# A change to a kernel

A Trainium2 kernel in raw Bass. Each change is traced through the code before it is run; then its result is given, and at the end why.

## The inputs

The reference program's inputs, by name, type and shape:

~~~text
L0_attn_query: float32 [16, 1024, 512]
L0_attn_key_param: float32 [1, 32, 512]
L0_attn_Wq: float32 [512, 512]
L0_attn_bq: float32 [512]
L0_attn_Wk: float32 [512, 512]
L0_attn_bk: float32 [512]
L0_attn_Wv: float32 [512, 512]
L0_attn_bv: float32 [512]
L0_attn_Wo: float32 [512, 512]
L0_attn_bo: float32 [512]
L0_ffn_Win: float32 [512, 64]
L0_ffn_bin_: float32 [64]
L0_ffn_W1: float32 [64, 16]
L0_ffn_b1: float32 [64, 16]
L0_ffn_W2: float32 [64, 16]
L0_ffn_b2: float32 [64]
L0_ffn_Wout: float32 [64, 512]
L0_ffn_bout: float32 [512]
~~~

## The kernel

This version passes the check below. Parts that the changes do not touch are left out, as marked.

~~~python
from contextlib import ExitStack
import concourse.bass as bass
from concourse import mybir
F32 = mybir.dt.float32
F32R = mybir.dt.float32r
BF16 = mybir.dt.bfloat16
I32 = mybir.dt.int32
ALU = mybir.AluOpType
ACT = mybir.ActivationFunctionType
AX = mybir.AxisListType
P = 128
GROUP = 4
UNROLL = 16
LOWEST = -3.0e38
EPS = 1e-5
LAG_X = 0
LAG_SCORE = 1
LAG_SIDE = 2
LAG_STEP = 3
LAG_COUNT = 4
LAG_CHECK = 8
LAG_PROB = 9
LAG_VALUE = 24
LAG_WO = 25
LAG_NORM1 = 26
LAG_Y = 27
LAG_YT = 28
LAG_S = 29
LAG_HINGE = 32
LAG_OUT = 36
LAG_NORM2 = 37
LAG_FINAL = 38
FILL = 3
def build_kernel(nc, query, key_param, Wq, bq, Wk, bk, Wv, bv, Wo, bo,
                 Win, bin_, W1, b1, W2, b2, Wout, bout, out):
    B, L, D = query.shape
    S = key_param.shape[1]
    M, INNER = W1.shape
    HD = Wq.shape[1]
    E = 32
    H = HD // E
    C = D // P
    TILES = B * L // P
    KH = M * INNER // P
    HPC = P // S
    SCALE = 1.0 / float(E) ** 0.5
    TOP = 8
    assert D == HD == H * S == 512 and E == S == 32 and M * 2 == P and TILES % UNROLL == 0
    HALF = L // H
# ... lines 50 to 53 left out
    with ExitStack() as ctx:
        def sb(name, shape, dt=F32):
            return ctx.enter_context(nc.sbuf_tensor(name, shape, dt))
        def sem(name):
            return ctx.enter_context(nc.semaphore(name))
        XR, RR, YR, OR, UR, HR = 2, 2, 16, 2, 8, 2
        x_sb = sb("x_sb", [P, XR, D])
        xr_sb = sb("xr_sb", [P, RR, D])
        xT_hi = sb("xT_hi", [P, C, P], F32R)
        xT_lo = sb("xT_lo", [P, C, P], F32R)
# ... lines 64 to 69 left out
        above = sb("above", [P, D])
        side = sb("side", [P, D], BF16)
# ... lines 72 to 84 left out
        oT_hi = sb("oT_hi", [P, C, P], F32R)
        oT_lo = sb("oT_lo", [P, C, P], F32R)
# ... lines 87 to 93 left out
        y_sb = sb("y_sb", [P, YR, D])
        yT = sb("yT", [P, C, P])
        s_sb = sb("s_sb", [P, 2, GROUP * P])
        hinge = sb("hinge", [P, HR, GROUP * P])
# ... lines 98 to 106 left out
        A_hi = sb("A_hi", [P, C, D], F32R)
        A_lo = sb("A_lo", [P, C, D], F32R)
        Wo_hi = sb("Wo_hi", [P, C, D], F32R)
        Wo_lo = sb("Wo_lo", [P, C, D], F32R)
        V_blk = sb("V_blk", [P, H, P])
        bias_rows = sb("bias_rows", [P, D], F32R)
        pick_c = sb("pick_c", [P, P], F32R)
        pick_bo = sb("pick_bo", [P, P], F32R)
        WinD = sb("WinD", [P, C, 2, M])
        WoutD = sb("WoutD", [P, D])
        bout_bc = sb("bout_bc", [P, D])
        bin2 = sb("bin2", [P, 1])
        w1c = sb("w1c", [P, KH])
        b1c = sb("b1c", [P, KH])
        w2c = sb("w2c", [P, KH])
        b2c = sb("b2c", [P, 1])
        ident = sb("ident", [P, P])
# ... lines 124 to 129 left out
        rest = cum[:].rearrange("p h k -> p (h k)").rearrange("p (a s) -> p a s", s=S)
        ranked = top8[:].rearrange("p h k -> p (h k)").rearrange("p (a s) -> p a s", s=S)
        ones_s = sb("ones_s", [P, S])
        tau_some = sb("tau_some", [P, HPC])
        Wk_sb, Wv_sb, Wq_sb, Wo_sb = (y_sb[:, n * C:(n + 1) * C, :] for n in range(4))
        A_f, WqT = (u_flat[:, n * C * D:(n + 1) * C * D].rearrange("p (c n) -> p c n", c=C) for n in range(2))
        kp_sb, c_full, bo_row, bv_row = (
            hinge[0:S, 0, :], hinge[0:1, 1, :], s_sb[0:1, 0, :], s_sb[0:1, 1, :])
        K_blk = acc[:, 0, :].rearrange("p (c n) -> p c n", c=C)
        bk_c = sb("bk_c", [P, C])
        bq_c = sb("bq_c", [P, C])
        ones_row = sb("ones_row", [1, P])
        kpT4, keysT4 = (r.rearrange("p (c n) -> p c n", c=C) for r in (acc[:, 1, :], o_sb[:, 0, :]))
        banks = [ctx.enter_context(nc.psum_tensor(f"bank{i}", [P, 512], F32)) for i in range(8)]
        xT_ps, z_ps, uT_ps, v_ps, o_ps, ys_ps, f_ps = (
            banks[0], [banks[1], banks[2]], banks[3], banks[4], banks[5], banks[6], banks[7])
        s_x = [sem(f"s_x{i}") for i in range(XR)]
        s_store = [sem(f"s_store{i}") for i in range(OR)]
        s_xT, s_xhi, s_xlo = sem("s_xT"), sem("s_xhi"), sem("s_xlo")
        s_score, s_top, s_cum, s_cand, s_tau = sem("s_score"), sem("s_top"), sem("s_cum"), sem("s_cand"), sem("s_tau")
        s_u1, s_above, s_side, s_sums, s_sumc, s_twice, s_inv, s_step = (
            sem("s_u1"), sem("s_above"), sem("s_side"), sem("s_sums"), sem("s_sumc"), sem("s_twice"),
            sem("s_inv"), sem("s_step"))
        s_count2 = sem("s_count2")
        s_differs, s_opens, s_openr, s_checked = (
            sem("s_differs"), sem("s_opens"), sem("s_openr"), sem("s_checked"))
        s_u, s_uT, s_p, s_v, s_ohi, s_olo, s_o = (
            sem("s_u"), sem("s_uT"), sem("s_p"), sem("s_v"), sem("s_ohi"), sem("s_olo"), sem("s_o"))
        s_xr = [sem(f"s_xr{i}") for i in range(RR)]
        s_r1, s_mean1, s_var1, s_ve1, s_rstd1, s_shift1 = (
            sem("s_r1"), sem("s_mean1"), sem("s_var1"), sem("s_ve1"), sem("s_rstd1"), sem("s_shift1"))
        s_y, s_yb, s_yT, s_yTc, s_s = sem("s_y"), sem("s_yb"), sem("s_yT"), sem("s_yTc"), sem("s_s")
        s_sc = sem("s_sc")
        s_hinge, s_acc = sem("s_hinge"), sem("s_acc")
        s_f, s_r2, s_mean2, s_var2 = sem("s_f"), sem("s_r2"), sem("s_mean2"), sem("s_var2")
        s_foldc, s_folds = sem("s_foldc"), sem("s_folds")
        s_ve2, s_rstd2, s_shift2, s_final = sem("s_ve2"), sem("s_rstd2"), sem("s_shift2"), sem("s_final")
        s_const, s_wload, s_smm, s_sev, s_ready = (
            sem("s_const"), sem("s_wload"), sem("s_smm"), sem("s_sev"), sem("s_ready"))
        s_zero, s_blk, s_c = sem("s_zero"), sem("s_blk"), sem("s_c")
        block = ctx.enter_context(nc.Block())
        SLOTS = TILES + FILL * UNROLL
        def slots(eng, slot, head=FILL, total=SLOTS):
            for turn in range(head):
                for j in range(UNROLL):
                    slot(turn, j)
            with eng.Fori(head, TILES // UNROLL) as turn:
                for j in range(UNROLL):
                    slot(turn, j)
            for turn in range(TILES // UNROLL, total // UNROLL):
                for j in range(UNROLL):
                    slot(turn, j)
        def in_range(turn, j, lag):
            return not isinstance(turn, int) or 0 <= turn * UNROLL + j - lag < TILES
        def so_far(turn, j, lag):
            n = turn * UNROLL + j - lag + 1
            return min(max(n, 0), TILES) if isinstance(n, int) else n
        def pair_place(turn, i):
            return (turn + i // UNROLL) % 2 * (H * C * P)
        def turns_of(turn, j, lag, ring):
            return turn * (UNROLL // ring) + (j - lag) // ring
        def batches(turn, j, half):
            lead = j - LAG_PROB
            if lead % GROUP < 2 and in_range(turn, j, LAG_PROB):
                yield lead - lead % GROUP, 2 * (lead % GROUP) + half
        def u_of(i):
            return u_sb[:, i // GROUP % 2, :, i % GROUP, :]
        def by_head(row):
            return row.rearrange("p (h s) -> p h s", h=H)
        def group_of(turn, i):
            return turn * (UNROLL // GROUP) + i // GROUP
        WLOADS = 23
        FILLS = 14 + S
        CONSTS = FILLS + 6
        @block.sync
        def _(sp):
            loads = [
                (kp_sb, key_param[0]),
                (Wk_sb, Wk.rearrange("(c p) n -> p c n", p=P)),
                (bk_c[:], bk.rearrange("(c p) -> p c", p=P)),
                (Wv_sb, Wv.rearrange("(c p) n -> p c n", p=P)),
                (bv_row, bv.rearrange("(a d) -> a d", a=1)),
                (Wq_sb, Wq.rearrange("(c p) n -> p c n", p=P)),
                (bq_c[:], bq.rearrange("(c p) -> p c", p=P)),
                (Wo_sb, Wo.rearrange("(c p) n -> p c n", p=P)),
                (bo_row, bo.rearrange("(a d) -> a d", a=1)),
                (WinD[:, :, 0, :], Win.rearrange("(c p) m -> p c m", p=P)),
                (WinD[:, :, 1, :], Win.rearrange("(c p) m -> p c m", p=P)),
                (bout_bc[:], bout.rearrange("(a d) -> a d", a=1).broadcast_to([P, D])),
                (b2c[0:M, :], b2.rearrange("(m a) -> m a", a=1)),
            ]
            for j in range(2):
                half = slice(j * M, (j + 1) * M)
                loads += [
                    (WoutD[half, :], Wout),
                    (bin2[half, :], bin_.rearrange("(m a) -> m a", a=1)),
                    (w1c[half, :], W1[:, j * KH:(j + 1) * KH]),
                    (b1c[half, :], b1[:, j * KH:(j + 1) * KH]),
                    (w2c[half, :], W2[:, j * KH:(j + 1) * KH]),
                ]
            sp.wait_ge(s_zero, 1)
            for dst, src in loads:
                sp.dma_start(dst, src, allow_slow_non_contiguous=True).then_inc(s_wload, 16)
            assert len(loads) == WLOADS
            LAG_STORE = LAG_FINAL + 2
            def slot(turn, j):
                base = turn * UNROLL
                if in_range(turn, j, 0):
                    tile = x_tiles[turn, j]
                    if not isinstance(turn, int) or base + j >= XR:
                        sp.wait_ge(s_xT, base + j - XR + 1)
                    sp.dma_start(x_sb[:, j % XR, :], tile).then_inc(s_x[j % XR], 16)
                if in_range(turn, j, LAG_NORM1):
                    i = j - LAG_NORM1
                    halves = [x_rows[turn + i // H, i % H, half] for half in range(2)]
                    if not isinstance(turn, int) or base + i >= RR:
                        sp.wait_ge(s_r1, base + i - RR + 1)
                    for half in range(2):
                        sp.dma_start(xr_sb[half * HALF:(half + 1) * HALF, i % RR, :], halves[half]).then_inc(s_xr[i % RR], 16)
                if in_range(turn, j, LAG_STORE):
                    i = j - LAG_STORE
                    halves = [out_rows[turn + i // H, i % H, half] for half in range(2)]
                    sp.wait_ge(s_final, base + i + 1)
                    for half in (1, 0):
                        sp.dma_start(halves[half], o_sb[half * HALF:(half + 1) * HALF, i % OR, :]).then_inc(
                                         s_store[i % OR], 16)
            slots(sp, slot)
            for r in range(OR):
                sp.wait_ge(s_store[r], 32 * (TILES // OR))
        @block.gpsimd
        def _(pool):
            nc.gpsimd.memset(b2c[:], 0.0).then_inc(s_zero, 1)
            nc.gpsimd.memset(ident[:], 0.0).then_inc(s_const, 1)
            nc.gpsimd.memset(go_on[:], 1.0).then_inc(s_const, 1)
            nc.gpsimd.memset(ones_s[:], 1.0).then_inc(s_const, 1)
            nc.gpsimd.memset(K_blk, 0.0).then_inc(s_const, 1)
            nc.gpsimd.memset(V_blk[:], 0.0).then_inc(s_const, 1)
            nc.gpsimd.memset(bias_rows[:].bitcast(F32), 0.0).then_inc(s_const, 1)
            nc.gpsimd.memset(pick_c[:].bitcast(F32), 0.0).then_inc(s_const, 1)
            nc.gpsimd.memset(pick_bo[:].bitcast(F32), 0.0).then_inc(s_const, 1)
            nc.gpsimd.memset(ones_row[:], 1.0).then_inc(s_const, 1)
            nc.gpsimd.memset(minus_half[:], -0.5).then_inc(s_const, 1)
            nc.gpsimd.memset(eps[:], EPS).then_inc(s_const, 1)
            nc.gpsimd.memset(per_row[:], -1.0 / D).then_inc(s_const, 1)
            nc.gpsimd.memset(per_row_sq[:], -1.0 / D ** 1.5).then_inc(s_const, 1)
            for k in range(S):
                nc.gpsimd.memset(rank_inv[:, k:k + 1], 1.0 / (k + 1)).then_inc(s_const, 1)
            nc.gpsimd.memset(ones_col[:], 1.0).then_inc(s_const, 1)
            pool.wait_ge(s_const, FILLS)
            nc.gpsimd.memset(go_on[:, :, 0:1], 0.0).then_inc(s_const, 1)
            for n, (pick, row) in enumerate(((pick_c, 0), (pick_c, E), (pick_bo, 2 * E), (pick_bo, 3 * E))):
                pool.wait_ge(s_const, FILLS + 1 + n)
                nc.gpsimd.memset(pick[row:row + 1, :].bitcast(F32), 1.0).then_inc(s_const, 1)
            pool.wait_ge(s_const, FILLS + 5)
            nc.gpsimd.affine_select(out=ident[:], in_=ident[:], compare_op=ALU.not_equal, fill=1.0,
                                    base=0, pattern=[[-1, P]], channel_multiplier=1).then_inc(s_const, 1)
            pool.wait_ge(s_wload, 16 * WLOADS)
            pool.wait_ge(s_const, CONSTS)
            def mean(t0, par, s_rows, total, s_mean, minus_mean, shift_sq, s_shift):
                if not isinstance(t0, int) or t0 >= 3:
                    pool.wait_ge(s_shift, t0 - 2)
                pool.wait_ge(s_rows, t0)
                nc.gpsimd.tensor_tensor(shift_sq[:, par:par + 1], total[:, par:par + 1], per_row_sq[:],
                                        ALU.mult).then_inc(s_mean, 1)
                nc.gpsimd.tensor_tensor(minus_mean[:, par:par + 1], total[:, par:par + 1], per_row[:],
                                        ALU.mult).then_inc(s_mean, 1)
            def norm(t0, par, s_var, var, s_ve, ve, s_mean, minus_mean, s_rstd, rstd, s_shift, shift, s_used):
                if not isinstance(t0, int) or t0 >= 2:
                    pool.wait_ge(s_rstd, t0 - 1)
                pool.wait_ge(s_var, t0)
                nc.gpsimd.tensor_tensor(ve[:], var[:, par:par + 1], eps[:], ALU.add).then_inc(s_ve, 1)
                if not isinstance(t0, int) or t0 >= 3:
                    pool.wait_ge(s_used, t0 - 2)
                    pool.wait_ge(s_shift, t0 - 2)
                pool.wait_ge(s_ve, t0)
                nc.gpsimd.tensor_tensor(rstd[:, par:par + 1], ve[:], minus_half[:], ALU.pow).then_inc(s_rstd, 1)
                pool.wait_ge(s_mean, 2 * t0)
                pool.wait_ge(s_rstd, t0)
                nc.gpsimd.tensor_tensor(shift[:, par:par + 1], minus_mean[:, par:par + 1], rstd[:, par:par + 1],
                                        ALU.mult).then_inc(s_shift, 1)
            def fold(s_in, t1, row, s_out):
                halves = by_head(row[:]).rearrange("p h (a s) -> p h a s", a=2)
                pool.wait_ge(s_in, t1)
                nc.gpsimd.tensor_tensor(halves[:, :, 0, :], halves[:, :, 0, :], halves[:, :, 1, :],
                                        ALU.add).then_inc(s_out, 1)
            def slot(turn, j):
                base = turn * UNROLL
# ... lines 317 to 321 left out
                    i = j - LAG_FINAL
                    norm(base + i + 1, i % 2, s_var2, var2, s_ve2, ve2, s_mean2, minus_mean2, s_rstd2, rstd2,
                         s_shift2, shift2, s_final)
                if in_range(turn, j, LAG_NORM1):
                    i = j - LAG_NORM1
                    mean(base + i + 1, i % 2, s_r1, sum1, s_mean1, minus_mean1, shift_sq1, s_shift1)
                if in_range(turn, j, LAG_SIDE):
                    i = j - LAG_SIDE
                    fold(s_side, base + i + 1, side, s_foldc)
                    fold(s_above, base + i + 1, above, s_folds)
                if in_range(turn, j, LAG_NORM2):
                    i = j - LAG_NORM2
                    mean(base + i + 1, i % 2, s_r2, sum2, s_mean2, minus_mean2, shift_sq2, s_shift2)
                if in_range(turn, j, LAG_YT):
                    i = j - LAG_YT
                    pool.wait_ge(s_yT, base + i + 1)
                    nc.gpsimd.tensor_tensor(y_sb[:, i % YR, :], y_sb[:, i % YR, :], bout_bc[:],
                                            ALU.add).then_inc(s_yb, 1)
            slots(pool, slot)
        STEPS = ([("kpT", c) for c in range(C)] + [("keysT", c) for c in range(C)] + [("V", 0)]
                 + [("WqT", c) for c in range(C)] + [("c", 0)] + [("A", c) for c in range(C)])
        def done(name):
            return max(i for i, (n, _) in enumerate(STEPS) if n == name) + 1
        @block.tensor
        def _(pe):
            pe.wait_ge(s_wload, 16 * WLOADS)
            pe.wait_ge(s_const, CONSTS)
            for n, (name, c) in enumerate(STEPS):
                ps = banks[n % 8]
                if n >= 8:
                    pe.wait_ge(s_sev, n - 7)
                here = slice(c * P, (c + 1) * P)
                if name == "kpT":
                    mm = nc.tensor.transpose(ps[:, 0:S], kp_sb[:, here], ident[0:S, 0:S])
                elif name == "keysT":
                    if c == 0:
                        pe.wait_ge(s_sev, done("kpT"))
                    for d in range(C):
                        mm = nc.tensor.matmul(ps[:, 0:P], Wk_sb[:, d, here], kpT4[:, d, :],
                                              start=(d == 0), stop=(d == C - 1))
                elif name == "V":
                    pe.wait_ge(s_sev, done("keysT"))
                    for d in range(C):
                        nc.tensor.matmul(ps[:], keysT4[:, d, :], Wv_sb[:, d, :], start=(d == 0), stop=False)
                    mm = nc.tensor.matmul(ps[:], ones_row[:], bv_row, start=False, stop=True)
                elif name == "WqT":
                    for d in range(C):
                        mm = nc.tensor.transpose(ps[:, d * P:(d + 1) * P], Wq_sb[:, d, here], ident[:])
                elif name == "c":
                    pe.wait_ge(s_blk, C)
                    for k in range(C):
                        mm = nc.tensor.matmul(ps[0:1, k * P:(k + 1) * P], bq_c[:, k:k + 1], K_blk[:, k, :],
                                              start=True, stop=True)
                else:
                    if c == 0:
                        pe.wait_ge(s_sev, done("WqT"))
                    for k in range(C):
                        mm = nc.tensor.matmul(ps[:, k * P:(k + 1) * P], WqT[:, k, here], K_blk[:, k, :],
                                              start=True, stop=True)
                mm.then_inc(s_smm, 1)
            pe.wait_ge(s_ready, 4)
            pe.wait_ge(s_c, 4)
            pe.wait_ge(s_sev, len(STEPS))
            def three_pass(ps, hi, lo, w_hi, w_lo):
                for c in range(C):
                    nc.tensor.matmul(ps[:], hi[:, c, :], w_hi[:, c, :], start=False, stop=False)
                    nc.tensor.matmul(ps[:], hi[:, c, :], w_lo[:, c, :], start=False, stop=False)
                    mm = nc.tensor.matmul(ps[:], lo[:, c, :], w_hi[:, c, :], start=False, stop=(c == C - 1))
                return mm
            def probabilities(turn, j, half):
                for lead, b in batches(turn, j, half):
                    base = turn * UNROLL
                    if b == 0:
                        pe.wait_ge(s_checked, group_of(turn, lead) + 1)
                    if not isinstance(turn, int) or base + lead + b >= 1:
                        pe.wait_ge(s_p, base + lead + b)
                    for a in range(HPC):
                        mm = nc.tensor.transpose(
                            uT_ps[:, a * P:(a + 1) * P],
                            u_sb[:, lead // GROUP % 2, HPC * b + a].rearrange("p g s -> p (g s)"), ident[:])
                    mm.then_inc(s_uT, 1)
            def slot(turn, j):
                base = turn * UNROLL
                if in_range(turn, j, LAG_SCORE):
                    i = j - LAG_SCORE
                    pe.wait_ge(s_xhi, base + i + 1)
                    pe.wait_ge(s_xlo, base + i + 1)
                    if not isinstance(turn, int) or base + i >= 2:
                        pe.wait_ge(s_u1, base + i - 1)
                    z = z_ps[i % 2]
                    nc.tensor.matmul(z[:], pick_c[:], bias_rows[:], start=True, stop=False)
                    three_pass(z, xT_hi, xT_lo, A_hi, A_lo).then_inc(s_score, 1)
                lead = j - LAG_CHECK
                if lead % GROUP == 0 and in_range(turn, j, LAG_CHECK):
                    pe.wait_ge(s_differs, group_of(turn, lead) + 1)
                    if not isinstance(turn, int) or base + lead > 0:
                        pe.wait_ge(s_p, base + lead)
                    nc.tensor.matmul(uT_ps[0:1, 0:GROUP], ones_col[:], differs[:], start=True,
                                     stop=True).then_inc(s_opens, 1)
                if in_range(turn, j, LAG_X):
                    i = j - LAG_X
                    pe.wait_ge(s_x[i % XR], 16 * (turns_of(turn, j, LAG_X, XR) + 1))
                    if not isinstance(turn, int) or base + i >= 1:
                        pe.wait_ge(s_xhi, base + i)
                        pe.wait_ge(s_xlo, base + i)
                    for c in range(C):
                        mm = nc.tensor.transpose(xT_ps[:, c * P:(c + 1) * P], x_sb[:, i % XR, c * P:(c + 1) * P],
                                                 ident[:])
                    mm.then_inc(s_xT, 1)
                if in_range(turn, j, LAG_YT):
                    i = j - LAG_YT
                    pe.wait_ge(s_y, base + i + 1)
                    if not isinstance(turn, int) or base + i >= 1:
                        pe.wait_ge(s_sc, base + i)
                    for c in range(C):
                        mm = nc.tensor.transpose(ys_ps[:, c * P:(c + 1) * P], y_sb[:, i % YR, c * P:(c + 1) * P],
                                                 ident[:])
                    mm.then_inc(s_yT, 1)
                probabilities(turn, j, 0)
                if in_range(turn, j, LAG_WO):
                    i = j - LAG_WO
                    pe.wait_ge(s_ohi, base + i + 1)
                    pe.wait_ge(s_olo, base + i + 1)
                    if not isinstance(turn, int) or base + i >= 1:
                        pe.wait_ge(s_r1, base + i)
                    nc.tensor.matmul(o_ps[:], pick_bo[:], bias_rows[:], start=True, stop=False)
                    three_pass(o_ps, oT_hi, oT_lo, Wo_hi, Wo_lo).then_inc(s_o, 1)
                if in_range(turn, j, LAG_VALUE):
                    i = j - LAG_VALUE
                    if i % UNROLL == 0:
                        pe.wait_ge(s_p, base + i + UNROLL)
                    if not isinstance(turn, int) or base + i >= 1:
                        pe.wait_ge(s_olo, base + i)
                    nc.tensor.matmul(v_ps[:], V_blk[:, i % H, :],
                                     pT[:, bass.ds(pair_place(turn, i) + i % H * C * P, C * P)],
                                     start=True, stop=True).then_inc(s_v, 1)
                if in_range(turn, j, LAG_YT):
                    i = j - LAG_YT
                    pe.wait_ge(s_yTc, base + i + 1)
                    for c in range(C):
                        mm = nc.tensor.matmul(ys_ps[:, 0:P], WinD[:, c, :, :].rearrange("p a m -> p (a m)"),
                                              yT[:, c, :], start=(c == 0), stop=(c == C - 1))
                    mm.then_inc(s_s, 1)
                probabilities(turn, j, 1)
                if in_range(turn, j, LAG_OUT):
                    i = j - LAG_OUT
                    if i % GROUP == 0:
                        pe.wait_ge(s_acc, (group_of(turn, i) + 1) * KH)
                    if not isinstance(turn, int) or base + i >= 1:
                        pe.wait_ge(s_r2, base + i)
                    q = i % GROUP
                    nc.tensor.matmul(f_ps[:], acc[:, (i // GROUP) % 2, q * P:(q + 1) * P], WoutD[:],
                                     start=True, stop=True).then_inc(s_f, 1)
            slots(pe, slot)
        @block.scalar
        def _(act):
            for n, (name, c) in enumerate(STEPS):
                ps = banks[n % 8]
                act.wait_ge(s_smm, n + 1)
                if name == "kpT":
                    for a in range(HPC):
                        cp = nc.scalar.copy(kpT4[:, c, a * S:(a + 1) * S], ps[:, 0:S])
                    cp.then_inc(s_sev, 1)
                elif name == "keysT":
                    nc.scalar.activation(keysT4[:, c, :], ps[:, 0:P], ACT.Identity,
                                         bias=bk_c[:, c:c + 1]).then_inc(s_sev, 1)
                elif name == "V":
                    act.wait_ge(s_const, CONSTS)
                    for a in range(HPC):
                        rows = slice(a * S, (a + 1) * S)
# ... lines 492 to 499 left out
            def probabilities(turn, j, half):
                for lead, b in batches(turn, j, half):
                    base = turn * UNROLL
                    jc, h0 = (lead // GROUP) % C, HPC * b
                    act.wait_ge(s_uT, base + lead + b + 1)
                    if not isinstance(turn, int) or base + lead >= 2 * UNROLL:
                        act.wait_ge(s_v, base + (lead - lead % UNROLL) - 2 * UNROLL + h0 + HPC)
                    place = pT[:, bass.ds(pair_place(turn, lead) + h0 * C * P, HPC * C * P)]
                    nc.scalar.activation(place.rearrange("p (a c n) -> p a c n", a=HPC, c=C)[:, :, jc, :],
                                         uT_ps[:].rearrange("p (a n) -> p a n", a=HPC),
                                         ACT.Relu).then_inc(s_p, 1)
            def square(turn, j, lag, s_mean, s_before, n_before, shift_sq, s_ve, var, s_var):
                i = j - lag
                t0 = turn * UNROLL + i + 1
                act.wait_ge(s_mean, 2 * t0)
                if not isinstance(t0, int) or t0 >= 3:
                    act.wait_ge(s_ve, t0 - 2)
                if not isinstance(n_before, int) or n_before > 0:
                    act.wait_ge(s_before, n_before)
                nc.scalar.activation(unread[:], y_sb[:, i % YR, :], ACT.Square,
                                     bias=shift_sq[:, i % 2:i % 2 + 1], scale=1.0 / D ** 0.5,
                                     accum_out=var[:, i % 2:i % 2 + 1]).then_inc(s_var, 1)
            def make_hinge(turn, j, half):
                i = j - LAG_HINGE
                lead = i - i % GROUP
                if not in_range(turn, 0, -lead):
                    return
                base, g, k = turn * UNROLL, group_of(turn, lead), 2 * (i % GROUP) + half
                if k == 0:
                    act.wait_ge(s_sc, base + lead + GROUP)
                if not isinstance(turn, int) or base + lead > 0 or k >= HR:
                    act.wait_ge(s_acc, g * KH + k - HR + 1)
                nc.scalar.activation(hinge[:, k % HR, :], s_sb[:, (lead // GROUP) % 2, :], ACT.Relu,
                                     bias=b1c[:, k:k + 1], scale=w1c[:, k:k + 1]).then_inc(s_hinge, 1)
            def slot(turn, j):
                base = turn * UNROLL
                if in_range(turn, j, LAG_WO):
                    i = j - LAG_WO
                    act.wait_ge(s_v, base + i + 1)
                    if not isinstance(turn, int) or base + i >= 1:
                        act.wait_ge(s_o, base + i)
                    nc.scalar.copy(oT_hi[:].rearrange("p c n -> p (c n)"), v_ps[:]).then_inc(s_ohi, 1)
                if in_range(turn, j, LAG_S):
                    i = j - LAG_S
                    par, q = (i // GROUP) % 2, i % GROUP
                    act.wait_ge(s_s, base + i + 1)
                    if not isinstance(turn, int) or base + i >= 2 * GROUP:
                        act.wait_ge(s_hinge, (group_of(turn, i) - 1) * KH)
                    nc.scalar.activation(s_sb[:, par, q * P:(q + 1) * P], ys_ps[:, 0:P], ACT.Identity,
                                         bias=bin2[:]).then_inc(s_sc, 1)
                if in_range(turn, j, LAG_FINAL):
                    i = j - LAG_FINAL
                    act.wait_ge(s_shift2, base + i + 1)
                    if not isinstance(turn, int) or base + i >= OR:
                        act.wait_ge(s_store[i % OR], 32 * turns_of(turn, j, LAG_FINAL, OR))
                    nc.scalar.activation(o_sb[:, i % OR, :], y_sb[:, i % YR, :], ACT.Identity,
                                         bias=shift2[:, i % 2:i % 2 + 1], scale=rstd2[:, i % 2:i % 2 + 1]
                                         ).then_inc(s_final, 1)
                if in_range(turn, j, LAG_Y):
                    i = j - LAG_Y
                    act.wait_ge(s_shift1, base + i + 1)
                    nc.scalar.activation(y_sb[:, i % YR, :], y_sb[:, i % YR, :], ACT.Identity,
                                         bias=shift1[:, i % 2:i % 2 + 1], scale=rstd1[:, i % 2:i % 2 + 1]
                                         ).then_inc(s_y, 1)
                if in_range(turn, j, LAG_COUNT):
                    i = j - LAG_COUNT
                    act.wait_ge(s_u, base + i + 1)
                    if (not isinstance(turn, int) or base + i >= UR) and i % GROUP == 0:
                        act.wait_ge(s_differs, group_of(turn, i) - 1)
                    if not isinstance(turn, int) or base + i >= 1:
                        act.wait_ge(s_count2, base + i)
                    for s_var, lag in ((s_var1, LAG_NORM1), (s_var2, LAG_NORM2)):
                        squares = so_far(turn, j - 1, lag)
# ... lines 573 to 589 left out
                if in_range(turn, j, LAG_SIDE):
# ... lines 591 to 595 left out
                    if (not isinstance(turn, int) or base + i >= UR) and i % GROUP == 0:
                        act.wait_ge(s_differs, group_of(turn, i) - 1)
                    nc.scalar.activation(side[:], u_raw[:, i % 2, :], ACT.Sign,
                                         accum_out=count1[:, i % UR:i % UR + 1]).then_inc(s_side, 1)
                    nc.scalar.activation(above[:], u_raw[:, i % 2, :], ACT.Relu).then_inc(s_above, 1)
                if in_range(turn, j, LAG_NORM1):
                    square(turn, j, LAG_NORM1, s_mean1, s_count2, so_far(turn, j, LAG_COUNT), shift_sq1, s_ve1,
# ... lines 603 to 611 left out
        def _(dve):
            dve.wait_ge(s_const, CONSTS)
            dve.wait_ge(s_sev, done("keysT"))
            for c in range(C):
                for a in range(HPC):
                    rows = slice(a * S, (a + 1) * S)
                    cp = nc.vector.tensor_copy(K_blk[rows, c, rows], keysT4[rows, c, 0:S])
                cp.then_inc(s_blk, 1)
            for n, (full, row, ready) in enumerate(((bo_row, 2 * E, 0), (c_full, 0, done("c")))):
                if ready:
                    dve.wait_ge(s_sev, ready)
                nc.vector.tensor_copy(bias_rows[row:row + 1, :], full).then_inc(s_c, 1)
                dve.wait_ge(s_c, 2 * n + 1)
                nc.vector.tensor_tensor(bias_rows[row + E:row + E + 1, :], full,
                                        bias_rows[row:row + 1, :].bitcast(F32), ALU.subtract).then_inc(s_c, 1)
            for n, (full, hi, lo, ready) in enumerate(((Wo_sb, Wo_hi, Wo_lo, 0), (A_f, A_hi, A_lo, done("A")))):
                if ready:
                    dve.wait_ge(s_sev, ready)
                nc.vector.tensor_copy(hi[:], full).then_inc(s_ready, 1)
                dve.wait_ge(s_ready, 2 * n + 1)
                nc.vector.tensor_tensor(lo[:], full, hi[:].bitcast(F32), ALU.subtract).then_inc(s_ready, 1)
            def spread(row):
                return row.unsqueeze(2).broadcast_to([P, H, S])
            def sort_tile(par, q):
                with dve.Fori(0, H // HPC) as quarter:
                    block = u_flat[:, bass.ds(quarter * (HPC * GROUP * S) + par * (H * GROUP * S), HPC * GROUP * S)]
# ... lines 638 to 659 left out
            def residual(t1, ps, s_prod, other, s_other, n_other, rows, total, s_mean, s_rows):
                dve.wait_ge(s_prod, t1)
                dve.wait_ge(s_other, n_other)
                if not isinstance(t1, int) or t1 >= 3:
                    dve.wait_ge(s_mean, 2 * t1 - 4)
                nc.vector.scalar_tensor_tensor(rows, ps[:], 0.0, other, ALU.add, ALU.add,
                                               accum_out=total).then_inc(s_rows, 1)
            def lower_half(row):
                return by_head(row[:])[:, :, 0:S // 2]
            def slot(turn, j):
# ... lines 670 to 687 left out
                if in_range(turn, j, LAG_STEP):
                    t1 = base + (j - LAG_STEP) + 1
                    dve.wait_ge(s_foldc, t1)
                    nc.vector.tensor_reduce(sum_side[:], lower_half(side), AX.X, ALU.add).then_inc(s_sumc, 1)
                    dve.wait_ge(s_folds, t1)
                    nc.vector.tensor_reduce(sum_above[:], lower_half(above), AX.X, ALU.add).then_inc(s_sums, 1)
                    dve.wait_ge(s_sumc, t1)
                    nc.vector.tensor_scalar(twice[:], sum_side[:], float(S), 2.0, ALU.add, ALU.max).then_inc(s_twice, 1)
                if in_range(turn, j, LAG_NORM1):
                    i = j - LAG_NORM1
                    if not isinstance(turn, int) or base + i >= YR:
                        dve.wait_ge(s_final, base + i - YR + 1)
                    residual(base + i + 1, o_ps, s_o, xr_sb[:, i % RR, :], s_xr[i % RR],
                             32 * (turns_of(turn, j, LAG_NORM1, RR) + 1), y_sb[:, i % YR, :],
                             sum1[:, i % 2:i % 2 + 1], s_mean1, s_r1)
                if in_range(turn, j, LAG_STEP):
                    t1 = base + (j - LAG_STEP) + 1
                    dve.wait_ge(s_twice, t1)
                    nc.vector.reciprocal(twice_inv[:], twice[:]).then_inc(s_inv, 1)
                if in_range(turn, j, LAG_NORM2):
# ... lines 708 to 716 left out
                if in_range(turn, j, LAG_STEP):
# ... lines 718 to 721 left out
                    nc.vector.scalar_tensor_tensor(u_of(i), spread(step[:]), -2.0, by_head(u_raw[:, i % 2, :]),
                                                   ALU.mult, ALU.add).then_inc(s_u, 1)
                if in_range(turn, j, LAG_SCORE) and not isinstance(turn, int):
                    dve.wait_ge(s_score, base + (j - LAG_SCORE) + 1)
# ... lines 726 to 791 left out
_INS = ['query', 'key_param', 'Wq', 'bq', 'Wk', 'bk', 'Wv', 'bv', 'Wo', 'bo']
_FFN = ['Win', 'bin_', 'W1', 'b1', 'W2', 'b2', 'Wout', 'bout']
_NAMES = ['L0_attn_' + n for n in _INS] + ['L0_ffn_' + n for n in _FFN]
_OUTS = [((16, 1024, 512), 'float32')]
def kernel(**inputs):
# ... lines 797 to 802 left out
    for name in _NAMES:
        a = _np.ascontiguousarray(inputs[name])
        arrays[f"in_{name}_dram"] = a
        args.append(nc.dram_tensor(f"in_{name}_dram", a.shape, _mybir.dt.from_np(a.dtype), kind="ExternalInput").ap())
    for i, (shape, dtype) in enumerate(_OUTS):
        dt = _mybir.dt.from_np(_np.dtype(dtype))
        args.append(nc.dram_tensor(f"out_{i}_dram", shape, dt, kind="ExternalOutput").ap())
# ... lines 810 to 814 left out
~~~

## The check

Each version is built for the chip and then run in the instruction-level simulator with its race detector on. The run must end, and the outputs must be finite and agree with the reference within bounds. A version can fail by a data race, a semaphore race, a deadlock, NaN or inf, wrong values, a read of memory that it has not written, or a refusal by the build. The simulator fills memory that was never written with NaN and refuses most reads of bytes that still belong to an earlier tile.

## Change 1, to the kernel above

~~~diff
--- before.py
+++ after.py
@@ -20,16 +20,18 @@
 LAG_COUNT = 4
 LAG_CHECK = 8
 LAG_PROB = 9
+LAG_XB = 25
 LAG_VALUE = 24
 LAG_WO = 25
 LAG_NORM1 = 26
 LAG_Y = 27
 LAG_YT = 28
 LAG_S = 29
-LAG_HINGE = 32
-LAG_OUT = 36
-LAG_NORM2 = 37
-LAG_FINAL = 38
+LAG_SC = 30
+LAG_HINGE = 33
+LAG_OUT = 37
+LAG_NORM2 = 38
+LAG_FINAL = 39
 FILL = 3
 def build_kernel(nc, query, key_param, Wq, bq, Wk, bk, Wv, bv, Wo, bo,
                  Win, bin_, W1, b1, W2, b2, Wout, bout, out):
@@ -111,8 +113,9 @@
         V_blk = sb("V_blk", [P, H, P])
         bias_rows = sb("bias_rows", [P, D], F32R)
         pick_c = sb("pick_c", [P, P], F32R)
-        pick_bo = sb("pick_bo", [P, P], F32R)
-        WinD = sb("WinD", [P, C, 2, M])
+        bo_bc = sb("bo_bc", [P, D])
+        Win_sb = sb("Win_sb", [P, C, M])
+        s_rows = sb("s_rows", [P, 2, M])
         WoutD = sb("WoutD", [P, D])
         bout_bc = sb("bout_bc", [P, D])
         bin2 = sb("bin2", [P, 1])
@@ -133,12 +136,12 @@
         tau_some = sb("tau_some", [P, HPC])
         Wk_sb, Wv_sb, Wq_sb, Wo_sb = (y_sb[:, n * C:(n + 1) * C, :] for n in range(4))
         A_f, WqT = (u_flat[:, n * C * D:(n + 1) * C * D].rearrange("p (c n) -> p c n", c=C) for n in range(2))
-        kp_sb, c_full, bo_row, bv_row = (
-            hinge[0:S, 0, :], hinge[0:1, 1, :], s_sb[0:1, 0, :], s_sb[0:1, 1, :])
+        kp_sb, c_full, bv_row = (
+            hinge[0:S, 0, :], hinge[0:1, 1, :], s_sb[0:1, 1, :])
         K_blk = acc[:, 0, :].rearrange("p (c n) -> p c n", c=C)
         bk_c = sb("bk_c", [P, C])
         bq_c = sb("bq_c", [P, C])
-        ones_row = sb("ones_row", [1, P])
+        ones_row = above[0:1, 0:P]
         kpT4, keysT4 = (r.rearrange("p (c n) -> p c n", c=C) for r in (acc[:, 1, :], o_sb[:, 0, :]))
         banks = [ctx.enter_context(nc.psum_tensor(f"bank{i}", [P, 512], F32)) for i in range(8)]
         xT_ps, z_ps, uT_ps, v_ps, o_ps, ys_ps, f_ps = (
@@ -158,8 +161,9 @@
         s_xr = [sem(f"s_xr{i}") for i in range(RR)]
         s_r1, s_mean1, s_var1, s_ve1, s_rstd1, s_shift1 = (
             sem("s_r1"), sem("s_mean1"), sem("s_var1"), sem("s_ve1"), sem("s_rstd1"), sem("s_shift1"))
+        s_xb = sem("s_xb")
         s_y, s_yb, s_yT, s_yTc, s_s = sem("s_y"), sem("s_yb"), sem("s_yT"), sem("s_yTc"), sem("s_s")
-        s_sc = sem("s_sc")
+        s_srow, s_sT, s_sc = sem("s_srow"), sem("s_sT"), sem("s_sc")
         s_hinge, s_acc = sem("s_hinge"), sem("s_acc")
         s_f, s_r2, s_mean2, s_var2 = sem("s_f"), sem("s_r2"), sem("s_mean2"), sem("s_var2")
         s_foldc, s_folds = sem("s_foldc"), sem("s_folds")
@@ -198,9 +202,9 @@
             return row.rearrange("p (h s) -> p h s", h=H)
         def group_of(turn, i):
             return turn * (UNROLL // GROUP) + i // GROUP
-        WLOADS = 23
-        FILLS = 14 + S
-        CONSTS = FILLS + 6
+        WLOADS = 22
+        FILLS = 13 + S
+        CONSTS = FILLS + 4
         @block.sync
         def _(sp):
             loads = [
@@ -212,9 +216,8 @@
                 (Wq_sb, Wq.rearrange("(c p) n -> p c n", p=P)),
                 (bq_c[:], bq.rearrange("(c p) -> p c", p=P)),
                 (Wo_sb, Wo.rearrange("(c p) n -> p c n", p=P)),
-                (bo_row, bo.rearrange("(a d) -> a d", a=1)),
-                (WinD[:, :, 0, :], Win.rearrange("(c p) m -> p c m", p=P)),
-                (WinD[:, :, 1, :], Win.rearrange("(c p) m -> p c m", p=P)),
+                (bo_bc[:], bo.rearrange("(a d) -> a d", a=1).broadcast_to([P, D])),
+                (Win_sb[:], Win.rearrange("(c p) m -> p c m", p=P)),
                 (bout_bc[:], bout.rearrange("(a d) -> a d", a=1).broadcast_to([P, D])),
                 (b2c[0:M, :], b2.rearrange("(m a) -> m a", a=1)),
             ]
@@ -266,8 +269,7 @@
             nc.gpsimd.memset(V_blk[:], 0.0).then_inc(s_const, 1)
             nc.gpsimd.memset(bias_rows[:].bitcast(F32), 0.0).then_inc(s_const, 1)
             nc.gpsimd.memset(pick_c[:].bitcast(F32), 0.0).then_inc(s_const, 1)
-            nc.gpsimd.memset(pick_bo[:].bitcast(F32), 0.0).then_inc(s_const, 1)
-            nc.gpsimd.memset(ones_row[:], 1.0).then_inc(s_const, 1)
+            nc.gpsimd.memset(ones_row, 1.0).then_inc(s_const, 1)
             nc.gpsimd.memset(minus_half[:], -0.5).then_inc(s_const, 1)
             nc.gpsimd.memset(eps[:], EPS).then_inc(s_const, 1)
             nc.gpsimd.memset(per_row[:], -1.0 / D).then_inc(s_const, 1)
@@ -277,10 +279,10 @@
             nc.gpsimd.memset(ones_col[:], 1.0).then_inc(s_const, 1)
             pool.wait_ge(s_const, FILLS)
             nc.gpsimd.memset(go_on[:, :, 0:1], 0.0).then_inc(s_const, 1)
-            for n, (pick, row) in enumerate(((pick_c, 0), (pick_c, E), (pick_bo, 2 * E), (pick_bo, 3 * E))):
+            for n, row in enumerate((0, E)):
                 pool.wait_ge(s_const, FILLS + 1 + n)
-                nc.gpsimd.memset(pick[row:row + 1, :].bitcast(F32), 1.0).then_inc(s_const, 1)
-            pool.wait_ge(s_const, FILLS + 5)
+                nc.gpsimd.memset(pick_c[row:row + 1, :].bitcast(F32), 1.0).then_inc(s_const, 1)
+            pool.wait_ge(s_const, FILLS + 3)
             nc.gpsimd.affine_select(out=ident[:], in_=ident[:], compare_op=ALU.not_equal, fill=1.0,
                                     base=0, pattern=[[-1, P]], channel_multiplier=1).then_inc(s_const, 1)
             pool.wait_ge(s_wload, 16 * WLOADS)
@@ -332,6 +334,11 @@
                 if in_range(turn, j, LAG_NORM2):
                     i = j - LAG_NORM2
                     mean(base + i + 1, i % 2, s_r2, sum2, s_mean2, minus_mean2, shift_sq2, s_shift2)
+                if in_range(turn, j, LAG_XB):
+                    i = j - LAG_XB
+                    pool.wait_ge(s_xr[i % RR], 32 * (turns_of(turn, j, LAG_XB, RR) + 1))
+                    nc.gpsimd.tensor_tensor(xr_sb[:, i % RR, :], xr_sb[:, i % RR, :], bo_bc[:],
+                                            ALU.add).then_inc(s_xb, 1)
                 if in_range(turn, j, LAG_YT):
                     i = j - LAG_YT
                     pool.wait_ge(s_yT, base + i + 1)
@@ -363,7 +370,7 @@
                     pe.wait_ge(s_sev, done("keysT"))
                     for d in range(C):
                         nc.tensor.matmul(ps[:], keysT4[:, d, :], Wv_sb[:, d, :], start=(d == 0), stop=False)
-                    mm = nc.tensor.matmul(ps[:], ones_row[:], bv_row, start=False, stop=True)
+                    mm = nc.tensor.matmul(ps[:], ones_row, bv_row, start=False, stop=True)
                 elif name == "WqT":
                     for d in range(C):
                         mm = nc.tensor.transpose(ps[:, d * P:(d + 1) * P], Wq_sb[:, d, here], ident[:])
@@ -380,11 +387,11 @@
                                               start=True, stop=True)
                 mm.then_inc(s_smm, 1)
             pe.wait_ge(s_ready, 4)
-            pe.wait_ge(s_c, 4)
+            pe.wait_ge(s_c, 2)
             pe.wait_ge(s_sev, len(STEPS))
-            def three_pass(ps, hi, lo, w_hi, w_lo):
+            def three_pass(ps, hi, lo, w_hi, w_lo, start):
                 for c in range(C):
-                    nc.tensor.matmul(ps[:], hi[:, c, :], w_hi[:, c, :], start=False, stop=False)
+                    nc.tensor.matmul(ps[:], hi[:, c, :], w_hi[:, c, :], start=start and c == 0, stop=False)
                     nc.tensor.matmul(ps[:], hi[:, c, :], w_lo[:, c, :], start=False, stop=False)
                     mm = nc.tensor.matmul(ps[:], lo[:, c, :], w_hi[:, c, :], start=False, stop=(c == C - 1))
                 return mm
@@ -410,7 +417,7 @@
                         pe.wait_ge(s_u1, base + i - 1)
                     z = z_ps[i % 2]
                     nc.tensor.matmul(z[:], pick_c[:], bias_rows[:], start=True, stop=False)
-                    three_pass(z, xT_hi, xT_lo, A_hi, A_lo).then_inc(s_score, 1)
+                    three_pass(z, xT_hi, xT_lo, A_hi, A_lo, start=False).then_inc(s_score, 1)
                 lead = j - LAG_CHECK
                 if lead % GROUP == 0 and in_range(turn, j, LAG_CHECK):
                     pe.wait_ge(s_differs, group_of(turn, lead) + 1)
@@ -432,7 +439,9 @@
                     i = j - LAG_YT
                     pe.wait_ge(s_y, base + i + 1)
                     if not isinstance(turn, int) or base + i >= 1:
-                        pe.wait_ge(s_sc, base + i)
+                        pe.wait_ge(s_srow, base + i)
+                    if not isinstance(turn, int) or base + i >= 2:
+                        pe.wait_ge(s_sc, base + i - 1)
                     for c in range(C):
                         mm = nc.tensor.transpose(ys_ps[:, c * P:(c + 1) * P], y_sb[:, i % YR, c * P:(c + 1) * P],
                                                  ident[:])
@@ -444,8 +453,7 @@
                     pe.wait_ge(s_olo, base + i + 1)
                     if not isinstance(turn, int) or base + i >= 1:
                         pe.wait_ge(s_r1, base + i)
-                    nc.tensor.matmul(o_ps[:], pick_bo[:], bias_rows[:], start=True, stop=False)
-                    three_pass(o_ps, oT_hi, oT_lo, Wo_hi, Wo_lo).then_inc(s_o, 1)
+                    three_pass(o_ps, oT_hi, oT_lo, Wo_hi, Wo_lo, start=True).then_inc(s_o, 1)
                 if in_range(turn, j, LAG_VALUE):
                     i = j - LAG_VALUE
                     if i % UNROLL == 0:
@@ -459,9 +467,16 @@
                     i = j - LAG_YT
                     pe.wait_ge(s_yTc, base + i + 1)
                     for c in range(C):
-                        mm = nc.tensor.matmul(ys_ps[:, 0:P], WinD[:, c, :, :].rearrange("p a m -> p (a m)"),
-                                              yT[:, c, :], start=(c == 0), stop=(c == C - 1))
+                        mm = nc.tensor.matmul(ys_ps[:, 0:M], yT[:, c, :], Win_sb[:, c, :], start=(c == 0),
+                                              stop=(c == C - 1))
                     mm.then_inc(s_s, 1)
+                if in_range(turn, j, LAG_S):
+                    i = j - LAG_S
+                    pe.wait_ge(s_srow, base + i + 1)
+                    n_y = so_far(turn, j, LAG_YT)
+                    pe.wait_ge(s_yTc, n_y)
+                    nc.tensor.transpose(ys_ps[:, P:2 * P], s_rows[:].rearrange("p a m -> p (a m)"),
+                                        ident[:]).then_inc(s_sT, 1)
                 probabilities(turn, j, 1)
                 if in_range(turn, j, LAG_OUT):
                     i = j - LAG_OUT
@@ -541,11 +556,17 @@
                     nc.scalar.copy(oT_hi[:].rearrange("p c n -> p (c n)"), v_ps[:]).then_inc(s_ohi, 1)
                 if in_range(turn, j, LAG_S):
                     i = j - LAG_S
+                    act.wait_ge(s_s, base + i + 1)
+                    if not isinstance(turn, int) or base + i >= 1:
+                        act.wait_ge(s_sT, base + i)
+                    nc.scalar.copy(s_rows[:], ys_ps[:, 0:M].unsqueeze(1).broadcast_to([P, 2, M])).then_inc(s_srow, 1)
+                if in_range(turn, j, LAG_SC):
+                    i = j - LAG_SC
                     par, q = (i // GROUP) % 2, i % GROUP
-                    act.wait_ge(s_s, base + i + 1)
+                    act.wait_ge(s_sT, base + i + 1)
                     if not isinstance(turn, int) or base + i >= 2 * GROUP:
                         act.wait_ge(s_hinge, (group_of(turn, i) - 1) * KH)
-                    nc.scalar.activation(s_sb[:, par, q * P:(q + 1) * P], ys_ps[:, 0:P], ACT.Identity,
+                    nc.scalar.activation(s_sb[:, par, q * P:(q + 1) * P], ys_ps[:, P:2 * P], ACT.Identity,
                                          bias=bin2[:]).then_inc(s_sc, 1)
                 if in_range(turn, j, LAG_FINAL):
                     i = j - LAG_FINAL
@@ -617,13 +638,11 @@
                     rows = slice(a * S, (a + 1) * S)
                     cp = nc.vector.tensor_copy(K_blk[rows, c, rows], keysT4[rows, c, 0:S])
                 cp.then_inc(s_blk, 1)
-            for n, (full, row, ready) in enumerate(((bo_row, 2 * E, 0), (c_full, 0, done("c")))):
-                if ready:
-                    dve.wait_ge(s_sev, ready)
-                nc.vector.tensor_copy(bias_rows[row:row + 1, :], full).then_inc(s_c, 1)
-                dve.wait_ge(s_c, 2 * n + 1)
-                nc.vector.tensor_tensor(bias_rows[row + E:row + E + 1, :], full,
-                                        bias_rows[row:row + 1, :].bitcast(F32), ALU.subtract).then_inc(s_c, 1)
+            dve.wait_ge(s_sev, done("c"))
+            nc.vector.tensor_copy(bias_rows[0:1, :], c_full).then_inc(s_c, 1)
+            dve.wait_ge(s_c, 1)
+            nc.vector.tensor_tensor(bias_rows[E:E + 1, :], c_full, bias_rows[0:1, :].bitcast(F32),
+                                    ALU.subtract).then_inc(s_c, 1)
             for n, (full, hi, lo, ready) in enumerate(((Wo_sb, Wo_hi, Wo_lo, 0), (A_f, A_hi, A_lo, done("A")))):
                 if ready:
                     dve.wait_ge(s_sev, ready)
@@ -697,8 +716,7 @@
                     i = j - LAG_NORM1
                     if not isinstance(turn, int) or base + i >= YR:
                         dve.wait_ge(s_final, base + i - YR + 1)
-                    residual(base + i + 1, o_ps, s_o, xr_sb[:, i % RR, :], s_xr[i % RR],
-                             32 * (turns_of(turn, j, LAG_NORM1, RR) + 1), y_sb[:, i % YR, :],
+                    residual(base + i + 1, o_ps, s_o, xr_sb[:, i % RR, :], s_xb, base + i + 1, y_sb[:, i % YR, :],
                              sum1[:, i % 2:i % 2 + 1], s_mean1, s_r1)
                 if in_range(turn, j, LAG_STEP):
                     t1 = base + (j - LAG_STEP) + 1
~~~

### Trace

1. The diff, hunk by hunk.
- Lags: LAG_XB = 25 and LAG_SC = 30 are new; HINGE, OUT, NORM2, FINAL become 33, 37, 38, 39.
- SBUF: `pick_bo` and `WinD` go; `bo_bc`, `Win_sb` and `s_rows` come; `ones_row` becomes `above[0:1, 0:P]`; `bo_row` goes.
- Semaphores: `s_xb`, `s_srow`, `s_sT` are new.
- Counts: WLOADS 22, FILLS 13+S, CONSTS FILLS+4, plus the matching loads and memsets.
- Pool: `xr_sb += bo_bc` at LAG_XB.
- PE: `three_pass` gets `start`; the `pick_bo` matmul goes; the Win matmul writes `ys_ps[:, 0:M]`; a transpose of `s_rows` writes `ys_ps[:, P:2*P]`.
- ACT: row copy at LAG_S, then `s_sb` evacuation at LAG_SC.
- DVE: `bias_rows` setup makes two `s_c` increments; the residual waits on `s_xb`.

2. Counts. Loads: 12 fixed plus 10 in the halves loop is 22. Fills: ident, go_on, ones_s, K_blk, V_blk, bias_rows, pick_c, ones_row, minus_half, eps, per_row, per_row_sq make 12, plus S, plus ones_col: 13+S. Then go_on, two pick rows and affine_select make 4; the waits FILLS+1, FILLS+2, FILLS+3 match. `s_c` ends at 2, as `pe.wait_ge(s_c, 2)` expects.

3. Does the `ones_row` alias collide with the main use of `above`? Pool fills it and PE reads it in step "V". ACT writes `above` only in its slots, after `act.wait_ge(s_smm, n + 1)` for every step and after the CONSTS wait in "V". Both the memset and the matmul are therefore before it. Closed.

4. `bias_rows` keeps rows 0 and E, written by DVE after the CONSTS wait and after `done("c")`. `pick_c` has ones in rows 0 and E. `o_ps` now begins with `start=start and c == 0`, which resets the bank's bits once; z still starts with the `pick_c` matmul. Closed.

5. Does the Pool add at lag 25 deadlock against the sync load at lag 26? For tile t, Pool at slot t+25 waits for the load that sync issues in its slot t+26. Sync first needs `s_xT >= t+25` (PE slot t+24) and `s_r1 >= t-1` (DVE slot t+24). DVE's residual of tile t-2 needs `s_xb >= t-1`, from Pool slot t+23. From sync on, the printed chain always goes to earlier slots. The store before it, tile t-16, needs ACT slot t+23. Part of the slots is left out; the printed lines show no cycle.

6. Ordering on `xr_sb`: DMA, then `s_xr` (32 per tile), Pool add, `s_xb`, DVE read, `s_r1`, next DMA. For tile 2, sync waits `s_r1 >= 1`; Pool waits `s_xr[0] >= 64`, where turns_of gives 1 and 32*(1+1) = 64. Every byte and increment is ordered. All rows receive the same `bo`, so the half-row layout does not matter.

7. Shapes. `yT[:, c, :]` as lhsT is [128, 128] and `Win_sb[:, c, :]` is [128, 64], so the output is tokens x 64. ACT copies it twice into `s_rows` [P, 2, 64]; transposed, this is 128 x tokens, both halves equal, as `WinD` gave. The zero-step read is a source only. The parameter named `s_rows` in `mean` and `residual` shadows the tensor locally, where a semaphore is meant. Harmless.

8. Space: bo_bc +2048, Win_sb +1024, s_rows +512, less pick_bo 512, WinD 2048, ones_row 512 (if its row took 512 bytes), is +512 bytes per partition. The total cannot be formed from the printed lines.

9. Bank 6 (`ys_ps`) in a middle slot, k = 100. PE transposes y of tile 72 over columns 0:512 after `s_srow >= 72` and `s_sc >= 71`, so row copy 71 and evacuation 70 are done. It waits `s_yTc >= 73`, makes matmul 72 into 0:64, then waits `s_srow >= 72` and `s_yTc >= 73` and transposes rows of tile 71 into 128:256.

10. Can ACT's row copy of tile 72 read the bank while transpose 71 writes it? ACT waits `s_s >= 73` and `act.wait_ge(s_sT, base + i)`, that is 72, which is transpose 71 complete. Closed. The same wait keeps `s_rows` from being overwritten before it is read.

11. Can transpose 71 overwrite columns 128:256 while ACT still evacuates tile 70? The `s_sc >= 71` wait in the YT branch of the same slot closes it. But that wait stands inside `if in_range(turn, j, LAG_YT)`, while the transpose stands in `if in_range(turn, j, LAG_S)`. First trip: at slot 29, transpose 0 has no predecessor. At slot 30, YT tile 2 waits `s_sc >= 1`, evacuation 0. Correct.

12. Last trip. TILES is 16*1024/128 = 128. Slot 155: YT handles tile 127 with `s_srow >= 127`, `s_sc >= 126` (evacuation 125), then transpose 126 raises `s_sT` to 127. Slot 156: YT would be tile 128, so it is skipped with its `s_sc` wait. LAG_S is tile 127, in range. Its waits are `s_srow >= 128` and `s_yTc >= 128` only.

13. What does ACT do then? In slot 156 the order is the row copy of tile 127 (after `s_s >= 128`, `s_sT >= 127`), incrementing `s_srow` to 128; then LAG_SC for tile 126 reads `ys_ps[:, P:2 * P]`, incrementing `s_sc` to 127. The increment that frees PE comes from the instruction before the evacuation. Evacuation 126 reads the same columns that transpose 127 writes.

14. Does another PE wait cover it? Between the LAG_S transposes of slots 155 and 156, PE may do probabilities (tiles of lag 9 are past 127), OUT of tile 118 with `s_r2 >= 118`, and score, check, X, WO and VALUE, all out of range. 118 % 4 is 2, so there is no `s_acc` wait. `s_yTc >= 128` concerns tile 127's y transposes, issued before `s_s` reached 128. Nothing waits for `s_sc >= 127`. The ACT queue being FIFO orders only ACT's own work.

15. The PSUM page of the Trainium skill says that two engines on one bank and quadrant at once collide, and orders must be semaphore-guarded by bank. Here even the columns are the same, all 128 partitions. The missing order exists on every schedule, at the last tile.

16. Remaining places. The HINGE shift keeps SC-to-hinge distance (30 to 33, as 29 to 32); `s_sc >= base + lead + GROUP` follows SC of lead+3 in slot lead+33. YR: residual of tile i waits for final of tile i-16, in slot i+23, before slot i+26. Largest lag is 41, below the 48 tail slots. hinge_step is left out and not judged.

17. Weighing: setup, bias and `xr_sb` parts close, and the steady state of bank 6 closes. The one fault is the tail: transpose 127 on PE is unordered with evacuation 126 on ACT. The forecast is a data race in PSUM bank 6, at slot 156.

Verdict before the run: it fails with a data race (chance of passing: 5 in 100).

### Result

The version failed with a data race.

~~~text
PsumBankConflict: PSUM bank conflict (core 0): PE WRITE(bank6) and the earlier Activation READ(bank6) both use PSUM bank 6, partitions 0-31, and nothing orders them: the earlier instruction is Activation instruction #1921 and engine PE is only synchronized with Activation instructions through #1920.
Prior Instruction I-11118 : ACT Activation wait:S[s_hinge]>=240 out=[dt.float32@s_sb_set+768:[[1024, 128], [1, 128]]] in=[dt.float32@bank6_set+128:[[512, 128], [1, 128]], dt.float32@bin2_set:[[1, 128], [1, 1]], 1, 0] func=ActivationFunctionType.Identity  update:S[s_sc]++1
Current Instruction I-7925 :  PE Matmult wait:S[s_yTc]>=128 out=[dt.float32@bank6_set+128:[[512, 128], [1, 128]]] in=[dt.float32@ident_set:[[128, 128], [1, 128]], dt.float32@s_rows_set:[[128, 128], [1, 128]]] start_tensor_calc=True stop_tensor_calc=True is_transpose=True tile_size=(128, 128) tile_position=(0, 0)  update:S[s_sT]++1
~~~

## Trying a fix

Steps 12 to 14 found this: I-7925, waiting `s_yTc` >= 128, is transpose 127, and I-11118 is evacuation 126, Activation #1921. PE is synchronized only through #1920. The `LAG_S` transpose needs its own wait for `s_sc` >= 127.

~~~diff
--- before.py
+++ after.py
@@ -474,4 +474,6 @@
                     i = j - LAG_S
                     pe.wait_ge(s_srow, base + i + 1)
+                    if not isinstance(turn, int) or base + i >= 1:
+                        pe.wait_ge(s_sc, base + i)
                     n_y = so_far(turn, j, LAG_YT)
                     pe.wait_ge(s_yTc, n_y)
~~~

For tile t the transpose now waits until evacuation t-1 has read the bank. While both branches run, the `LAG_YT` branch has already waited for the same count in that slot. In slot 156, evacuation 126 needs transpose 126, from PE slot 155, and older hinges, so no cycle appears. No space or increment changes. The left-out ACT and DVE lines could still hide a fault behind this late one, a small risk. Chance of passing: 92 in 100.

The patched version passed the check.

The run confirms that the one added wait, `pe.wait_ge(s_sc, base + i)`, cures the fault in the simulator; the patched version was not run on a chip. In slots where the `LAG_YT` branch also runs, that branch has already waited for the same count, so the patch adds order only in slot 156, where it is needed. It gives up no part of the change and no overlap that was safe. The pass does not show that any left-out line is free of faults with other inputs or on a chip.

## Why change 1 failed

The rule that decides the case is in the message and on the PSUM page of the Trainium skill: two engines that use one bank and quadrant must be ordered. Before the change, both PE writes to `ys_ps` for a tile stood in `LAG_YT` branches, behind `pe.wait_ge(s_sc, base + i)`, so no write after tile 0's, which has no earlier tile's evacuation before it, could run without that wait. By the same page an overlap on a chip raises a collision error and can give wrong reads, and the write could also replace unread data.

The trace in hindsight. The forecast was right. Steps 12 to 14 decided it, by following slot 156, and their counts hold on a recount: 128 tiles, `s_srow` 128, `s_sc` 127 needed, and OUT of tile 118 between the two transposes. Step 5 reached "the printed lines show no cycle" with part of the slots left out, and step 8 could not form a space total. The failing run already showed that the build accepted the kernel. The patched version keeps the buffers, the `above` alias and the Pool order with the `xr_sb` add, and its run ended, so both doubts close for the simulator. No second fault showed.

To carry over. When a software pipeline splits a stage so that one buffer or PSUM bank is shared by several lags, run the drain slots by hand: check that each write is still ordered after the last reads by other engines, through its own wait or through another that still runs, because a wait placed in an earlier stage's range test vanishes when that stage runs out of tiles.
